# A change to a kernel

A Trainium2 kernel in raw Bass. Each change is traced through the code before it is run; then its result is given, and at the end why.

## The inputs

From the reference program:

~~~python
kernel_name = 'mk_cond_resid_d1_seqx_r4_ac04f9'
~~~

The reference program's inputs, by name, type and shape:

~~~text
x: float32 [32, 64, 1024]
cond_512: float32 [32, 128]
L0_cond_weights: float32 [4, 64, 64, 3]
L0_cond_biases: float32 [4, 64]
L0_cond_mod_w: float32 [4, 64, 128]
L0_cond_mod_b: float32 [4, 64]
~~~

## The kernel

This version passes the check below. Parts that the changes do not touch are left out, as marked.

~~~python
from contextlib import ExitStack
import concourse.bass as bass
from concourse import mybir
F32 = mybir.dt.float32
F32R = mybir.dt.float32r
ACT = mybir.ActivationFunctionType
ALU = mybir.AluOpType
AX_X = mybir.AxisListType.X
P = 128
PASSES = ((0, 0), (0, 1), (1, 0))
BLUR = (1, 3, 3, 1)
BLURS = (1, 6, 15, 20, 15, 6, 1)
EYES = (0, 3, 6, 15, 20)
V_S0, V_A0, V_B0, V_E1, V_E2, V_D3, V_C, V_SB1, V_SB2, NVEC = range(10)
def modulated_conv_kernel(nc, x, cond, weights, biases, mod_w, mod_b, out):
    B, C, L = x.shape
    LAYERS, _, _, K = weights.shape
    STYLE = cond.shape[1]
    PAIRS = B // 2
    HALF = L // 2
    SCALE2 = 1.0 / (C * K * K)
    SCALE = float(SCALE2 ** 0.5)
    EPS = 1e-8
    BP = B + 2
    XW = L + 12
    NXS = HALF + 6
    NJ = (HALF + 4) // 2
    NM = HALF - 2
    NR, NA, NF, NH = 3, 2, 5, 7
    EDGE = 3
    ctx = ExitStack()
    with ctx:
        def sb(name, shape, dt=F32):
            return ctx.enter_context(nc.sbuf_tensor(name, shape, dt))
        def ps(name, shape):
            return ctx.enter_context(nc.psum_tensor(name, shape, F32))
        def sem(name):
            return ctx.enter_context(nc.semaphore(name))
        def per_slot(make, name, *a):
            return [make(f"{name}{s}", *a) for s in range(2)]
        ident = sb("ident", [P, P])
        wn = sb("wn", [C, LAYERS, C, K])
        mwn = sb("mwn", [P, 2, STYLE])
        cn = sb("cn", [B, STYLE])
        bn = sb("bn", [LAYERS, 2, C])
        biases2 = sb("biases2", [P, 2, LAYERS])
        mbias, bias = biases2[:, 0], biases2[:, 1]
        mwT = sb("mwT", [P, LAYERS, 2, C])
        cT = sb("cT", [P, B])
        style = sb("style", [P, LAYERS, B])
        style2 = sb("style2", [P, LAYERS, B])
        wsq = sb("wsq", [C, LAYERS, C, K])
        wsum = sb("wsum", [C, LAYERS, C])
        wsumT = sb("wsumT", [C, LAYERS, 2, C])
# ... lines 55 to 59 left out
        vec = sb("vec", [P, NVEC, BP])
        eyes = sb("eyes", [C, len(EYES), C])
        F_st = sb("F_st", [P, NF, C])
        V_st = sb("V_st", [P, 2, P])
        V_hl = sb("V_hl", [P, 2, 2, P], F32R)
        G_mv = sb("G_mv", [P, NA, C])
        w0T = sb("w0T", [P, K, C])
        w0_st = sb("w0_st", [P, 2, P])
# ... lines 68 to 71 left out
        z_st = sb("z_st", [P, 3, P])
        o_st = sb("o_st", [P, 3, C])
        xe = sb("xe", [C, 2, B, 8])
        xse = sb("xse", [C, 2, B, 8])
        x0e = sb("x0e", [C, 2, B, 7])
        ye = sb("ye", [P, 2, B, 6])
        ze = sb("ze", [P, 2, B, 5])
# ... lines 79 to 81 left out
        xin = [per_slot(sb, f"xin{par}_", [P, XW]) for par in range(2)]
# ... lines 83 to 91 left out
        p_l0 = per_slot(ps, "p_l0", [P, 2, 512])
        p_out = per_slot(ps, "p_out", [P, 512])
        p_R = ps("p_R", [P, 512])
        p_H = ps("p_H", [P, 512])
        zeroed = sem("zeroed")
        ident_made = sem("ident_made")
        eyes_made = sem("eyes_made")
        w_loaded = sem("w_loaded")
        mw_loaded = sem("mw_loaded")
        cond_loaded = sem("cond_loaded")
        b_loaded = sem("b_loaded")
        e_loaded = sem("e_loaded")
        x_loaded = [per_slot(sem, f"x_loaded{par}_") for par in range(2)]
        put = {n: sem(f"put_{n}") for n in ("styleT", "w02T", "wsumT", "style", "demod", "FT", "oT",
                                            "x0e", "ye", "ze", "oe", "zc", "oc")}
        copied = {n: sem(f"copied_{n}") for n in ("styleT", "w0_st", "w0h", "G_mv", "F_st", "Vh", "w02T", "o_st")}
        made = {n: sem(f"made_{n}") for n in ("wsum", "wsumT", "style2", "dt", "s0", "vec", "V", "w0l", "y_st",
                                              "zc", "xse", "x0e", "ye", "ze", "yc", "c", "oe")}
        pool_step = sem("pool_step")
        dve_step = sem("dve_step")
        act_step = sem("act_step")
# ... lines 113 to 132 left out
        def wait(eng, s, value):
            if not isinstance(value, int) or value > 0:
                eng.wait_ge(s, value)
        def col(v, n, lo=0, hi=P):
            return vec[lo:hi, v, bass.ds(n, 1)]
        block = ctx.enter_context(nc.Block())
        @block.gpsimd
        def _(pool):
            pool.dma_start(cn[:], cond).then_inc(cond_loaded, 16)
            pool.dma_start(bn[:, 0, :], mod_b).then_inc(b_loaded, 16)
            pool.dma_start(bn[:, 1, :], biases).then_inc(b_loaded, 16)
            for par in range(2):
                for s in range(2):
                    pool.memset(xin[par][s][:, 0:2], 0.0).then_inc(zeroed, 1)
                    pool.memset(xin[par][s][:, L:XW], 0.0).then_inc(zeroed, 1)
            pool.memset(ident[:], 0.0).then_inc(zeroed, 1)
            pool.memset(eyes[:], 0.0).then_inc(zeroed, 1)
            pool.wait_ge(zeroed, 10)
            pool.affine_select(out=ident[:], in_=ident[:], compare_op=ALU.not_equal, fill=1.0, base=0,
                               pattern=[[-1, P]], channel_multiplier=1).then_inc(ident_made, 1)
            for e, v in enumerate(EYES[1:], 1):
                pool.affine_select(out=eyes[:, e], in_=eyes[:, e], compare_op=ALU.not_equal, fill=float(v), base=0,
                                   pattern=[[-1, C]], channel_multiplier=1).then_inc(eyes_made, 1)
            for t in (w0_st, vec, V_st, z_st, xe, x0e, ye, ze):
                pool.memset(t[:], 0.0).then_inc(zeroed, 1)
            pool.wait_ge(w_loaded, 16)
            pool.wait_ge(zeroed, 18)
            V = [wn[:, 2, :, K - 1 - b] for b in range(K)]
            for rows, places in ((0, ((0, 0, 0), (1, 0, 2), (1, C, 1))), (C, ((0, 0, 1), (0, C, 0), (1, C, 2)))):
                if rows:
                    pool.wait_ge(pool_step, 3)
                for st, cols, k in places:
                    pool.tensor_copy(V_st[rows:rows + C, st, cols:cols + C], V[k]).then_inc(pool_step, 1)
            pool.wait_ge(pool_step, 6)
            count = 18
            for s in range(2):
                for rows, block in ((slice(0, C), NH), (slice(C, P), 0)):
                    pool.wait_ge(zeroed, count)
                    pool.memset(H_st[s][rows, :, block, :].bitcast(F32), 0.0).then_inc(zeroed, 1)
                    count += 1
            pool.wait_ge(zeroed, count)
            pool.wait_ge(made["s0"], 1)
            pool.wait_ge(e_loaded, 32)
            for side in range(2):
                pool.tensor_tensor(xse[:, side], xe[:, side],
                                   vec[0:C, V_S0, 0:B].unsqueeze(2).to_broadcast([C, B, 8]), ALU.mult)\
                    .then_inc(made["xse"], 1)
            pool.wait_ge(made["oe"], 1)
            def put_edges(p):
                for s in range(2):
                    wait(pool, stored[s], 16 * p)
                    n = p * 2 + s
                    pool.tensor_copy(ot[s][:, 0:EDGE], oe[:, bass.ds(n, 1), 0, :].rearrange("c a n -> c (a n)"))\
                        .then_inc(edge_put[s], 1)
                    pool.tensor_copy(ot[s][:, L - EDGE:L], oe[:, bass.ds(n, 1), 1, :].rearrange("c a n -> c (a n)"))\
                        .then_inc(edge_put[s], 1)
            put_edges(0)
            with pool.Fori(1, PAIRS) as p:
                put_edges(p)
        @block.sync
        def _(sp):
            sp.dma_start(mwn[:], mod_w.rearrange("(t l) c s -> (l c) t s", t=2)).then_inc(mw_loaded, 16)
            sp.dma_start(wn[:], weights.rearrange("l o i k -> o l i k")).then_inc(w_loaded, 16)
            def load(s, p, par):
                n = p * 2 + s
                wait(sp, xl_made[s], p - 1)
                wait(sp, xr_made[s], p - 1)
                src = x[bass.ds(n, 1), :, :].rearrange("a c l -> (a c) l")
                sp.dma_start(xin[par][s][0:C, 2:2 + L], src).then_inc(x_loaded[par][s], 16)
                sp.dma_start(xin[par][s][C:P, 1:1 + L], src).then_inc(x_loaded[par][s], 16)
            def place_H(p):
                wait(sp, Hl_made, p + 1)
                wait(sp, main_done[1], p)
                sp.dma_start(H_st[1][0:C, :, 0:NH, :].bitcast(F32), H_hl[C:P].bitcast(F32)).then_inc(H_placed[1], 16)
                sp.dma_start(H_st[1][C:P, :, 1:NH + 1, :].bitcast(F32), H_hl[C:P].bitcast(F32)).then_inc(H_placed[1], 16)
            def store(s, p):
                n = p * 2 + s
                wait(sp, out_made[s], 2 * (p + 1))
                wait(sp, edge_put[s], 2 * (p + 1))
                dst = out[bass.ds(n, 1), :, :].rearrange("a c l -> (a c) l")
                sp.dma_start(dst, ot[s][:]).then_inc(stored[s], 16)
            sp.wait_ge(zeroed, 8)
            load(0, 0, 0)
            load(1, 0, 0)
            load(0, 1, 1)
            load(1, 1, 1)
            sp.wait_ge(zeroed, 15)
            sp.dma_start(xe[:, 0, :, 1:8], x[:, :, 0:7].rearrange("b c n -> c b n")).then_inc(e_loaded, 16)
            sp.dma_start(xe[:, 1, :, 0:7], x[:, :, L - 7:L].rearrange("b c n -> c b n")).then_inc(e_loaded, 16)
            place_H(0)
            def turn(p, par):
                load(0, p + 2, par)
                store(0, p)
                load(1, p + 2, par)
                place_H(p + 1)
                store(1, p)
            load(0, 2, 0)
            load(1, 2, 0)
            place_H(1)
            store(0, 0)
            store(1, 0)
            turn(1, 1)
            with sp.Fori(1, PAIRS // 2 - 1) as i:
                turn(i * 2, 0)
                turn(i * 2 + 1, 1)
            p = PAIRS - 2
            store(0, p)
            place_H(p + 1)
            store(1, p)
            for s in range(2):
                store(s, PAIRS - 1)
            for s in range(2):
                sp.wait_ge(stored[s], 16 * PAIRS)
        @block.tensor
        def _(pe):
            pe.wait_ge(ident_made, 1)
            pe.wait_ge(mw_loaded, 16)
            pe.wait_ge(cond_loaded, 16)
            for t in range(2):
                pe.transpose(p_l0[0][:, 0, t * P:(t + 1) * P], mwn[:, t, :], ident[:])
            pe.transpose(p_l0[0][:, 0, 2 * P:2 * P + B], cn[:], ident[0:B, 0:B]).then_inc(put["styleT"], 1)
            pe.wait_ge(b_loaded, 32)
            for j in range(2):
                b0 = LAYERS * B + j * LAYERS
                for h in range(2):
                    pe.matmul(p_l0[0][h * C:(h + 1) * C, 1, b0:b0 + LAYERS], bn[:, j, :], ident[0:LAYERS, 0:LAYERS],
                              start=True, stop=True)
            pe.wait_ge(copied["styleT"], 1)
            for l in range(LAYERS):
                ins = pe.matmul(p_l0[0][:, 1, l * B:(l + 1) * B], mwT[:, l].rearrange("p a c -> p (a c)"), cT[:],
                                start=True, stop=True)
            ins.then_inc(put["style"], 1)
            pe.wait_ge(w_loaded, 16)
            for l in (0, 2):
                for k in range(K):
                    c0 = (l // 2 * K + k) * C
                    for h in range(2):
                        ins = pe.matmul(p_out[0][h * C:(h + 1) * C, c0:c0 + C], wn[:, l, :, k], ident[0:C, 0:C],
                                        start=True, stop=True)
            pe.wait_ge(zeroed, 10)
            for h, block, k in ((0, 0, 2), (1, 0, None), (0, 1, 0), (1, 1, 1)):
                c0 = (2 * K + block) * C
                ins = pe.matmul(p_out[0][h * C:(h + 1) * C, c0:c0 + C], wn[:, 3, :, 0 if k is None else k],
                                eyes[:, 0] if k is None else ident[0:C, 0:C], start=True, stop=True)
            ins.then_inc(put["w02T"], 1)
            pe.wait_ge(made["wsum"], 1)
            for l in range(LAYERS):
                ins = pe.transpose(p_l0[1][0:C, 0, l * C:(l + 1) * C], wsum[:, l, :], ident[0:C, 0:C])
            ins.then_inc(put["wsumT"], 1)
            eye = {v: eyes[:, e] for e, v in enumerate(EYES)}
            eye[1] = ident[0:C, 0:C]
            def blurred(bank, layer, blur, stacks):
                for m in range(stacks):
                    for j in range(K):
                        for h in range(2):
                            c = 2 * m + h
                            terms = [(k, blur[c - k]) for k in range(K) if 0 <= c - k < len(blur)] or [(0, 0)]
                            if j < len(terms):
                                k, v = terms[j]
                                ins = pe.matmul(bank[h * C:(h + 1) * C, m * C:(m + 1) * C], wn[:, layer, :, k],
                                                eye[v], start=(j == 0), stop=(j == len(terms) - 1),
                                                skip_group_check=True)
                return ins
            pe.wait_ge(eyes_made, 4)
            blurred(p_out[1], 3, BLUR, 3).then_inc(put["oT"], 1)
            pe.wait_ge(made["wsumT"], 1)
            pe.wait_ge(made["style2"], 1)
            for l in range(LAYERS):
                ins = pe.matmul(p_l0[1][:, 1, l * B:(l + 1) * B], wsumT[:, l].rearrange("p a c -> p (a c)"),
                                style2[0:C, l, :], start=True, stop=True)
            ins.then_inc(put["demod"], 1)
            def compose_R(p):
                for s in range(2):
                    wait(pe, Al_made[s], p + 1)
                    wait(pe, R_evac[s], p)
                for q, (a, b) in enumerate(PASSES):
                    for st in range(2):
                        ins = pe.matmul(p_R[:, st * 2 * C:(st + NA) * 2 * C], V_hl[:, a, st, :],
                                        A_sb[:, b].rearrange("p a s c -> p (a s c)"),
                                        start=(q == 0 and st == 0), stop=(q == 2 and st == 1),
                                        skip_group_check=True)
                ins.then_inc(R_done, 1)
            def compose_H(p):
                wait(pe, Hl_made, p)
                wait(pe, R_evac[0], p + 1)
                wait(pe, R_evac[1], p + 1)
                for c in range(NF):
                    for s in range(2):
                        ins = pe.matmul(p_H[s * C:(s + 1) * C, c * C:(c + NR) * C], F_st[:, c, :],
                                        R_sb[s][:].rearrange("p a c -> p (a c)"), start=(c == 0), stop=(c == NF - 1),
                                        skip_group_check=True)
                ins.then_inc(H_done, 1)
            def layer0(s, p):
                wait(pe, xl_made[s], p + 1)
                wait(pe, x0_evac[s], p)
                for bank in range(2):
                    for q, (a, b) in enumerate(PASSES):
                        for st in range(2):
                            e0 = bank * NJ + st
                            ins = pe.matmul(p_l0[s][:, bank, 0:NJ], w0_hl[:, a, st, :], xs[s][:, b, e0:e0 + NJ],
                                            start=(q == 0 and st == 0), stop=(q == 2 and st == 1))
                ins.then_inc(l0_done[s], 1)
            def main(s, p):
                if s == 0:
                    wait(pe, H_placed[0], 2 * (p + 1))
                else:
                    wait(pe, H_placed[1], 32 * (p + 1))
                wait(pe, x0l_made[s], p + 1)
                wait(pe, out_made[s], 2 * p)
                for q, (a, b) in enumerate(PASSES):
                    for t in range(4):
                        blk = NH - 1 - 2 * t
                        ins = pe.matmul(p_out[s][:, 0:NM],
                                        H_st[s][:, a, blk:blk + 2, :].rearrange("p a c -> p (a c)"),
                                        x0[s][:, b, t:t + NM], start=(q == 0 and t == 0), stop=(q == 2 and t == 3))
                ins.then_inc(main_done[s], 1)
            pe.wait_ge(made["w0l"], 1)
            pe.wait_ge(made["style2"], 1)
            pe.wait_ge(copied["styleT"], 1)
            layer0(0, 0)
            pe.wait_ge(made["dt"], 1)
            layer0(1, 0)
            pe.wait_ge(made["V"], 1)
            compose_R(0)
            blurred(p_H, 1, BLURS, NF).then_inc(put["FT"], 1)
            pe.wait_ge(copied["w02T"], 1)
            pe.wait_ge(made["yc"], 1)
            for k in range(3):
                ins = pe.matmul(p_out[0][:, 0:B], z_st[:, k, :], yc[:], start=(k == 0), stop=(k == 2))
            ins.then_inc(put["zc"], 1)
            pe.wait_ge(copied["F_st"], 1)
            compose_H(0)
            compose_R(1)
            pe.wait_ge(made["zc"], 1)
            pe.wait_ge(copied["o_st"], 1)
            for k in range(3):
                ins = pe.matmul(p_out[1][0:C, 0:B], o_st[:, k, :], zc[:], start=(k == 0), stop=(k == 2))
            ins.then_inc(put["oc"], 1)
            layer0(0, 1)
            pe.wait_ge(zeroed, 22)
            p_e = p_l0[1][:, 0]
            def edge_x0():
                pe.wait_ge(made["xse"], 2)
                pe.wait_ge(x0_evac[1], 1)
                for k in range(K):
                    ins = pe.matmul(p_e[0:C, 0:2 * B * 6], w0T[0:C, k, :], xse[:, :, :, k:k + 6],
                                    start=(k == 0), stop=(k == K - 1))
                ins.then_inc(put["x0e"], 1)
            def edge_y():
                pe.wait_ge(made["x0e"], 1)
                pe.wait_ge(made["y_st"], 1)
                for k in range(K):
                    c = 4 - 2 * k
                    ins = pe.matmul(p_e[:, 0:2 * B * 5], y_st[:, c:c + 2, :].rearrange("p a c -> p (a c)"),
                                    x0e[:, :, :, k:k + 5], start=(k == 0), stop=(k == K - 1))
                ins.then_inc(put["ye"], 1)
            def edge_z():
                pe.wait_ge(made["ye"], 1)
                pe.wait_ge(Hl_made, 2)
                for k in range(3):
                    ins = pe.matmul(p_H[:, 0:2 * B * 4], z_st[:, k, :], ye[:, :, :, k:k + 4],
                                    start=(k == 0), stop=(k == 2))
                ins.then_inc(put["ze"], 1)
            def edge_out():
                pe.wait_ge(made["ze"], 1)
                for k in range(3):
                    ins = pe.matmul(p_H[0:C, 0:2 * B * EDGE], o_st[:, k, :], ze[:, :, :, k:k + EDGE],
                                    start=(k == 0), stop=(k == 2))
                ins.then_inc(put["oe"], 1)
            def turn(p):
                main(0, p)
                compose_R(p + 1)
                layer0(0, p + 1)
                compose_H(p + 1)
                main(1, p)
                layer0(1, p + 1)
# ... lines 409 to 411 left out
            edge_y()
            pe.wait_ge(made["c"], 1)
            main(1, 0)
            edge_z()
# ... lines 416 to 422 left out
        def _(act):
            def copy(o, a, signal=act_step):
                act.activation(o, a, ACT.Copy).then_inc(signal, 1)
            act.wait_ge(zeroed, 1)
            act.activation(sqrt_warm[:], xin[0][0][:, 0:1], ACT.Sqrt)
            act.wait_ge(put["styleT"], 1)
            copy(cT[:], p_l0[0][:, 0, 2 * P:2 * P + B])
            for h in range(2):
                copy(mwT[:, :, h, :], p_l0[0][:, 0, 0:2 * P].rearrange("p (l c) -> p l c", c=C),
                     copied["styleT"] if h else act_step)
            act.wait_ge(zeroed, 11)
            act.wait_ge(put["w02T"], 1)
            wT = p_out[0][:, 0:3 * C].rearrange("p (k c) -> p k c", c=C)
            copy(w0_st[0:C, 0, 0:C], wT[0:C, 0])
            copy(w0_st[C:P, 0, 0:C], wT[C:P, 1])
# ... lines 438 to 440 left out
            copy(w0_st[C:P, 1, C:P], wT[C:P, 2], copied["w0_st"])
            act.wait_ge(copied["w0_st"], 1)
            copy(w0_hl[:, 0], w0_st[:], copied["w0h"])
            def split_x(s, p, par, use):
                wait(act, x_loaded[par][s], 32 * (use + 1))
                wait(act, l0_done[s], p)
                act.activation(xs[s][:, 0, 0:NXS - 1], xin[par][s][:, 0:2 * NXS - 2:2], ACT.Copy,
                               scale=col(V_S0, p * 2 + s)).then_inc(xh_made[s], 1)
            def make_A(s, p):
                wait(act, R_done, p)
                act.activation(A_sb[:, 0, :, s], G_mv[:], ACT.Copy, scale=col(V_E2, p * 2 + s)).then_inc(Ah_made[s], 1)
            def evac_R(s, p):
                wait(act, R_done, p + 1)
                wait(act, H_done, p)
                act.activation(R_sb[s][:], p_R[:, 0:NR * 2 * C].rearrange("p (a s c) -> p a s c", s=2, c=C)[:, :, s],
                               ACT.Copy, scale=col(V_E1, p * 2 + s)).then_inc(R_evac[s], 1)
            def evac_x0(s, p):
                wait(act, l0_done[s], p + 1)
                wait(act, x0l_made[s], p)
                n = p * 2 + s
                act.activation(x0f[s][:], p_l0[s][:, :, 0:NJ], ACT.Identity, scale=col(V_A0, n),
                               bias=col(V_B0, n)).then_inc(x0_evac[s], 1)
            def evac_H(p):
                wait(act, H_done, p + 1)
                wait(act, H_placed[0], 2 * p)
                wait(act, H_placed[1], 32 * p)
                act.activation(H_hl[:, 0], p_H[:, 0:NH * C].rearrange("p (a c) -> p a c", c=C), ACT.Copy)\
                   .then_inc(Hh_made, 1)
            def residual(s, p, par):
                wait(act, out_made[s], 2 * (p - 1))
                act.activation(xr[par][s][:], xin[par][s][0:C, 2:2 + L], ACT.Identity, bias=col(V_C, p * 2 + s, 0, C))\
                   .then_inc(xr_made[s], 1)
            act.wait_ge(made["s0"], 1)
            split_x(0, 0, 0, 0)
            split_x(1, 0, 0, 0)
            copy(G_mv[:], p_out[0][:, 2 * K * C:(2 * K + NA) * C].rearrange("p (a c) -> p a c", c=C), copied["G_mv"])
            act.wait_ge(put["oT"], 1)
            act.activation(o_st[:], p_out[1][:, 0:3 * C].rearrange("p (a c) -> p a c", c=C), ACT.Copy,
                           scale=0.125).then_inc(copied["o_st"], 1)
            act.wait_ge(made["dt"], 1)
            act.activation(dq[:], dt_[:], ACT.Sqrt).then_inc(sqrt_done, 1)
            act.wait_ge(pool_step, 6)
            copy(V_hl[:, 0], V_st[:], copied["Vh"])
            act.wait_ge(zeroed, 14)
            copy(w0T[:], wT)
            w2T = p_out[0][:, 3 * C:6 * C].rearrange("p (k c) -> p k c", c=C)
            copy(z_st[C:P, 0, 0:C], w2T[C:P, 0])
            copy(z_st[0:C, 1, 0:C], w2T[0:C, 1])
            copy(z_st[0:C, 1, C:P], w2T[0:C, 0])
            copy(z_st[C:P, 1, 0:C], w2T[C:P, 2])
            copy(z_st[C:P, 1, C:P], w2T[C:P, 1])
            copy(z_st[0:C, 2, C:P], w2T[0:C, 2], copied["w02T"])
            act.wait_ge(made["vec"], 1)
            act.wait_ge(copied["G_mv"], 1)
            make_A(0, 0)
            make_A(1, 0)
            evac_x0(0, 0)
            evac_R(0, 0)
            evac_R(1, 0)
            make_A(0, 1)
            make_A(1, 1)
            act.wait_ge(put["FT"], 1)
            act.activation(F_st[:], p_H[:, 0:NF * C].rearrange("p (a c) -> p a c", c=C), ACT.Copy,
                           scale=1.0 / 32).then_inc(copied["F_st"], 1)
            evac_x0(1, 0)
            split_x(0, 1, 1, 0)
# ... lines 507 to 512 left out
            split_x(1, 1, 1, 0)
            act.wait_ge(made["c"], 1)
            residual(0, 0, 0)
            residual(1, 0, 0)
# ... lines 517 to 520 left out
            def turn(p, par, use):
                split_x(0, p + 1, 1 - par, use)
                evac_R(0, p + 1)
                evac_R(1, p + 1)
                make_A(0, p + 2)
                make_A(1, p + 2)
                evac_x0(0, p + 1)
                split_x(1, p + 1, 1 - par, use)
                residual(0, p + 1, 1 - par)
                evac_H(p + 1)
                residual(1, p + 1, 1 - par)
                evac_x0(1, p + 1)
# ... lines 533 to 536 left out
        def _(dve):
            n_step = [0]
            def step(ins, name=None):
                if name:
                    ins.then_inc(made[name], 1)
                    last[0] = (made[name], 1)
                else:
                    n_step[0] += 1
                    ins.then_inc(dve_step, 1)
                    last[0] = (dve_step, n_step[0])
            last = [None]
            def then():
                dve.wait_ge(*last[0])
            def tt(o, a, b, op, name=None):
                step(dve.tensor_tensor(o, a, b, op), name)
            def ts(o, a, s1, s2=None, op0=ALU.mult, op1=ALU.bypass, name=None):
                if s2 is None:
                    step(dve.tensor_scalar(o, a, s1, None, op0), name)
                else:
                    step(dve.tensor_scalar(o, a, s1, s2, op0, op1), name)
            def stt(o, a, s1, b, op0, op1, name=None):
                step(dve.scalar_tensor_tensor(out=o, in0=a, scalar=s1, in1=b, op0=op0, op1=op1), name)
            dve.wait_ge(w_loaded, 16)
            tt(wsq[:], wn[:], wn[:], ALU.mult)
            then()
            step(dve.tensor_reduce(wsum[:], wsq[:], AX_X, ALU.add), "wsum")
            dve.wait_ge(put["style"], 1)
            dve.wait_ge(zeroed, 12)
            ts(biases2[:].rearrange("p j l -> p (j l)"), p_l0[0][:, 1, LAYERS * B:LAYERS * (B + 2)], 1.0)
            then()
            tt(style[:], p_l0[0][:, 1, 0:LAYERS * B].rearrange("p (l b) -> p l b", b=B),
# ... lines 568 to 570 left out
            tt(style2[:], style[:], style[:], ALU.mult, "style2")
            dve.wait_ge(put["wsumT"], 1)
            for h in range(2):
                ts(wsumT[:, :, h, :], p_l0[1][0:C, 0, 0:LAYERS * C].rearrange("p (l c) -> p l c", c=C), 1.0,
                   name="wsumT" if h else None)
            def make_A(s, p):
                wait(dve, Ah_made[s], p + 1)
                dve.scalar_tensor_tensor(out=A_sb[:, 1, :, s], in0=G_mv[:], scalar=col(V_E2, p * 2 + s),
                                         in1=A_sb[:, 0, :, s].bitcast(F32), op0=ALU.mult, op1=ALU.subtract)\
                    .then_inc(Al_made[s], 1)
            def split_x(s, p, par):
                wait(dve, xh_made[s], p + 1)
                dve.scalar_tensor_tensor(out=xs[s][:, 1, 0:NXS - 1], in0=xin[par][s][:, 0:2 * NXS - 2:2],
                                         scalar=col(V_S0, p * 2 + s), in1=xs[s][:, 0, 0:NXS - 1].bitcast(F32),
                                         op0=ALU.mult, op1=ALU.subtract).then_inc(xl_made[s], 1)
            def split_x0(s, p):
                wait(dve, x0_evac[s], p + 1)
                wait(dve, main_done[s], p)
                src = x0f[s][:].rearrange("p a j -> p (a j)")
                dve.tensor_copy(x0[s][:, 0, :], src).then_inc(x0h_made[s], 1)
                dve.wait_ge(x0h_made[s], p + 1)
                dve.tensor_tensor(x0[s][:, 1, :], src, x0[s][:, 0, :].bitcast(F32), ALU.subtract)\
                    .then_inc(x0l_made[s], 1)
            def evac_H(p):
                wait(dve, Hh_made, p + 1)
                dve.tensor_tensor(H_hl[:, 1], p_H[:, 0:NH * C].rearrange("p (a c) -> p a c", c=C),
                                  H_hl[:, 0].bitcast(F32), ALU.subtract).then_inc(Hl_made, 1)
                dve.wait_ge(Hl_made, p + 1)
                wait(dve, main_done[0], p)
                for h in range(2):
                    dve.tensor_copy(H_st[0][h * C:(h + 1) * C, :, h:h + NH, :], H_hl[0:C].bitcast(F32))\
                       .then_inc(H_placed[0], 1)
            def finish(s, p, par):
                wait(dve, main_done[s], p + 1)
                wait(dve, xr_made[s], p + 1)
                wait(dve, stored[s], 16 * p)
                n = p * 2 + s
                k = NM - 1
                for h, (m0, c0) in enumerate(((1, EDGE + 1), (0, EDGE))):
                    cols = slice(c0, c0 + 2 * k - 1, 2)
                    dve.scalar_tensor_tensor(out=ot[s][:, cols], in0=p_out[s][h * C:(h + 1) * C, m0:m0 + k],
                                             scalar=col(V_D3, n, h * C, (h + 1) * C), in1=xr[par][s][:, cols],
                                             op0=ALU.mult, op1=ALU.add).then_inc(out_made[s], 1)
            dve.wait_ge(copied["w0h"], 1)
            tt(w0_hl[:, 1], w0_st[:], w0_hl[:, 0].bitcast(F32), ALU.subtract, "w0l")
            split_x(0, 0, 0)
            split_x(1, 0, 0)
            dve.wait_ge(put["demod"], 1)
            ts(dt_[:], p_l0[1][:, 1, 0:LAYERS * B].rearrange("p (l b) -> p l b", b=B), SCALE2, EPS,
               ALU.mult, ALU.add, "dt")
            dve.wait_ge(sqrt_done, 1)
            step(dve.reciprocal(dr[:], dq[:]))
            then()
            tt(da[:], dr[:], dr[:], ALU.mult)
# ... lines 625 to 634 left out
            ts(vec[:, V_B0, 0:B], dm[:, 1, :], bias[:, 0:1], name="vec")
            dve.wait_ge(copied["Vh"], 1)
            tt(V_hl[:, 1], V_st[:], V_hl[:, 0].bitcast(F32), ALU.subtract, "V")
            make_A(0, 0)
# ... lines 639 to 648 left out
            def bc(v, rows, width):
                return vec[rows, v, 0:B].unsqueeze(2).to_broadcast([rows.stop - rows.start, B, width])
            lo, all_ = slice(0, C), slice(0, P)
            split_x(0, 1, 1)
            dve.wait_ge(put["zc"], 1)
            tt(zc[:], p_out[0][:, 0:B], vec[:, V_E2, 0:B], ALU.mult)
            then()
            tt(zc[:], zc[:], vec[:, V_SB2, 0:B], ALU.add, "zc")
            evac_H(0)
            dve.wait_ge(put["oc"], 1)
            tt(vec[0:C, V_C, 0:B], p_out[1][0:C, 0:B], vec[0:C, V_D3, 0:B], ALU.mult)
            then()
# ... lines 661 to 672 left out
            tt(u[3], u[3], w[0], ALU.add)
            then()
            ts(y_st[:], u_st[:], 0.25, name="y_st")
            dve.wait_ge(zeroed, 18)
            def edge(dst, src, rows, width, scale, offset, name, times=1.0):
                d = [dst[:, side, :, 1 - side:1 - side + width] for side in range(2)]
                for side in range(2):
                    a = src[rows, side * B * width:(side + 1) * B * width].rearrange("p (b n) -> p b n", n=width)
                    tt(d[side], a, bc(scale, rows, width), ALU.mult)
                then()
                for side in range(2):
                    stt(d[side], bc(offset, rows, width), times, d[side], ALU.mult, ALU.add,
                        name if side and name else None)
            p_e = p_l0[1][:, 0]
            def edge_x0():
                dve.wait_ge(put["x0e"], 1)
                edge(x0e, p_e, lo, 6, V_A0, V_B0, "x0e")
            def edge_y():
                dve.wait_ge(put["ye"], 1)
                edge(ye, p_e, all_, 5, V_E1, V_SB1, None, 2.0)
                then()
                stt(ye[0:C, 0, :, 1], vec[0:C, V_SB1, 0:B], -0.25, ye[0:C, 0, :, 1], ALU.mult, ALU.add)
                stt(ye[C:P, 1, :, 4], vec[C:P, V_SB1, 0:B], -0.25, ye[C:P, 1, :, 4], ALU.mult, ALU.add, "ye")
            def edge_z():
                dve.wait_ge(put["ze"], 1)
                edge(ze, p_H, all_, 4, V_E2, V_SB2, "ze")
            def edge_out():
                dve.wait_ge(put["oe"], 1)
                for op in range(3):
                    for side in range(2):
                        d = oe[:, :, side, :]
                        if op == 0:
                            a = p_H[0:C, side * B * EDGE:(side + 1) * B * EDGE]
                            tt(d, a.rearrange("p (b n) -> p b n", n=EDGE), bc(V_D3, lo, EDGE), ALU.mult)
                        elif op == 1:
                            ts(d, d, bias[0:C, 3:4], op0=ALU.add)
                        else:
                            first = 4 if side else 1
                            tt(d, d, xe[:, side, :, first:first + EDGE], ALU.add, "oe" if side else None)
                    if op < 2:
                        then()
            def turn(p, par):
                split_x(0, p + 1, 1 - par)
                finish(0, p, par)
                make_A(0, p + 2)
                make_A(1, p + 2)
                split_x(1, p + 1, 1 - par)
                split_x0(0, p + 1)
                evac_H(p + 1)
                finish(1, p, par)
                split_x0(1, p + 1)
# ... lines 724 to 740 left out
_INS = ["x", "cond_512", "L0_cond_weights", "L0_cond_biases", "L0_cond_mod_w", "L0_cond_mod_b"]
def kernel(**inputs):
# ... lines 743 to 748 left out
    for name in _INS:
        a = _np.ascontiguousarray(inputs[name])
        arrays[f"in_{name}_dram"] = a
        args.append(nc.dram_tensor(f"in_{name}_dram", a.shape, _mybir.dt.from_np(a.dtype), kind="ExternalInput").ap())
    shape = inputs["x"].shape
    args.append(nc.dram_tensor("out_0_dram", shape, _mybir.dt.float32, kind="ExternalOutput").ap())
# ... lines 755 to 758 left out
~~~

## The check

Each version is built for the chip and then run in the instruction-level simulator with its race detector on. The run must end, and the outputs must be finite and agree with the reference within bounds. A version can fail by a data race, a semaphore race, a deadlock, NaN or inf, wrong values, a read of memory that it has not written, or a refusal by the build. The simulator fills memory that was never written with NaN and refuses most reads of bytes that still belong to an earlier tile.

## Change 1, to the kernel above

~~~diff
--- before.py
+++ after.py
@@ -93,6 +93,7 @@
         p_out = per_slot(ps, "p_out", [P, 512])
         p_R = ps("p_R", [P, 512])
         p_H = ps("p_H", [P, 512])
+        padded = sem("padded")
         zeroed = sem("zeroed")
         ident_made = sem("ident_made")
         eyes_made = sem("eyes_made")
@@ -102,7 +103,7 @@
         b_loaded = sem("b_loaded")
         e_loaded = sem("e_loaded")
         x_loaded = [per_slot(sem, f"x_loaded{par}_") for par in range(2)]
-        put = {n: sem(f"put_{n}") for n in ("styleT", "w02T", "wsumT", "style", "demod", "FT", "oT",
+        put = {n: sem(f"put_{n}") for n in ("styleT", "w0T", "w2T", "wsumT", "style", "demod", "GT", "FT", "oT",
                                             "x0e", "ye", "ze", "oe", "zc", "oc")}
         copied = {n: sem(f"copied_{n}") for n in ("styleT", "w0_st", "w0h", "G_mv", "F_st", "Vh", "w02T", "o_st")}
         made = {n: sem(f"made_{n}") for n in ("wsum", "wsumT", "style2", "dt", "s0", "vec", "V", "w0l", "y_st",
@@ -138,25 +139,19 @@
         block = ctx.enter_context(nc.Block())
         @block.gpsimd
         def _(pool):
-            pool.dma_start(cn[:], cond).then_inc(cond_loaded, 16)
-            pool.dma_start(bn[:, 0, :], mod_b).then_inc(b_loaded, 16)
-            pool.dma_start(bn[:, 1, :], biases).then_inc(b_loaded, 16)
-            for par in range(2):
-                for s in range(2):
-                    pool.memset(xin[par][s][:, 0:2], 0.0).then_inc(zeroed, 1)
-                    pool.memset(xin[par][s][:, L:XW], 0.0).then_inc(zeroed, 1)
             pool.memset(ident[:], 0.0).then_inc(zeroed, 1)
             pool.memset(eyes[:], 0.0).then_inc(zeroed, 1)
-            pool.wait_ge(zeroed, 10)
+            pool.wait_ge(zeroed, 2)
             pool.affine_select(out=ident[:], in_=ident[:], compare_op=ALU.not_equal, fill=1.0, base=0,
                                pattern=[[-1, P]], channel_multiplier=1).then_inc(ident_made, 1)
             for e, v in enumerate(EYES[1:], 1):
                 pool.affine_select(out=eyes[:, e], in_=eyes[:, e], compare_op=ALU.not_equal, fill=float(v), base=0,
                                    pattern=[[-1, C]], channel_multiplier=1).then_inc(eyes_made, 1)
-            for t in (w0_st, vec, V_st, z_st, xe, x0e, ye, ze):
+            for t in (z_st, xe, x0e, ye, ze):
                 pool.memset(t[:], 0.0).then_inc(zeroed, 1)
             pool.wait_ge(w_loaded, 16)
-            pool.wait_ge(zeroed, 18)
+            pool.wait_ge(zeroed, 7)
+            pool.wait_ge(padded, 11)
             V = [wn[:, 2, :, K - 1 - b] for b in range(K)]
             for rows, places in ((0, ((0, 0, 0), (1, 0, 2), (1, C, 1))), (C, ((0, 0, 1), (0, C, 0), (1, C, 2)))):
                 if rows:
@@ -164,7 +159,7 @@
                 for st, cols, k in places:
                     pool.tensor_copy(V_st[rows:rows + C, st, cols:cols + C], V[k]).then_inc(pool_step, 1)
             pool.wait_ge(pool_step, 6)
-            count = 18
+            count = 7
             for s in range(2):
                 for rows, block in ((slice(0, C), NH), (slice(C, P), 0)):
                     pool.wait_ge(zeroed, count)
@@ -211,12 +206,12 @@
                 wait(sp, edge_put[s], 2 * (p + 1))
                 dst = out[bass.ds(n, 1), :, :].rearrange("a c l -> (a c) l")
                 sp.dma_start(dst, ot[s][:]).then_inc(stored[s], 16)
-            sp.wait_ge(zeroed, 8)
+            sp.wait_ge(padded, 8)
             load(0, 0, 0)
             load(1, 0, 0)
             load(0, 1, 1)
             load(1, 1, 1)
-            sp.wait_ge(zeroed, 15)
+            sp.wait_ge(zeroed, 4)
             sp.dma_start(xe[:, 0, :, 1:8], x[:, :, 0:7].rearrange("b c n -> c b n")).then_inc(e_loaded, 16)
             sp.dma_start(xe[:, 1, :, 0:7], x[:, :, L - 7:L].rearrange("b c n -> c b n")).then_inc(e_loaded, 16)
             place_H(0)
@@ -251,37 +246,43 @@
             for t in range(2):
                 pe.transpose(p_l0[0][:, 0, t * P:(t + 1) * P], mwn[:, t, :], ident[:])
             pe.transpose(p_l0[0][:, 0, 2 * P:2 * P + B], cn[:], ident[0:B, 0:B]).then_inc(put["styleT"], 1)
+            pe.wait_ge(copied["styleT"], 1)
+            for l in range(LAYERS):
+                ins = pe.matmul(p_l0[0][:, 1, l * B:(l + 1) * B], mwT[:, l].rearrange("p a c -> p (a c)"), cT[:],
+                                start=True, stop=True)
             pe.wait_ge(b_loaded, 32)
             for j in range(2):
                 b0 = LAYERS * B + j * LAYERS
                 for h in range(2):
-                    pe.matmul(p_l0[0][h * C:(h + 1) * C, 1, b0:b0 + LAYERS], bn[:, j, :], ident[0:LAYERS, 0:LAYERS],
-                              start=True, stop=True)
-            pe.wait_ge(copied["styleT"], 1)
-            for l in range(LAYERS):
-                ins = pe.matmul(p_l0[0][:, 1, l * B:(l + 1) * B], mwT[:, l].rearrange("p a c -> p (a c)"), cT[:],
-                                start=True, stop=True)
+                    ins = pe.matmul(p_l0[0][h * C:(h + 1) * C, 1, b0:b0 + LAYERS], bn[:, j, :],
+                                    ident[0:LAYERS, 0:LAYERS], start=True, stop=True)
             ins.then_inc(put["style"], 1)
-            pe.wait_ge(w_loaded, 16)
-            for l in (0, 2):
-                for k in range(K):
-                    c0 = (l // 2 * K + k) * C
-                    for h in range(2):
-                        ins = pe.matmul(p_out[0][h * C:(h + 1) * C, c0:c0 + C], wn[:, l, :, k], ident[0:C, 0:C],
-                                        start=True, stop=True)
-            pe.wait_ge(zeroed, 10)
-            for h, block, k in ((0, 0, 2), (1, 0, None), (0, 1, 0), (1, 1, 1)):
-                c0 = (2 * K + block) * C
-                ins = pe.matmul(p_out[0][h * C:(h + 1) * C, c0:c0 + C], wn[:, 3, :, 0 if k is None else k],
-                                eyes[:, 0] if k is None else ident[0:C, 0:C], start=True, stop=True)
-            ins.then_inc(put["w02T"], 1)
             pe.wait_ge(made["wsum"], 1)
             for l in range(LAYERS):
                 ins = pe.transpose(p_l0[1][0:C, 0, l * C:(l + 1) * C], wsum[:, l, :], ident[0:C, 0:C])
             ins.then_inc(put["wsumT"], 1)
+            def taps_transposed(l, c0):
+                for k in range(K):
+                    for h in range(2):
+                        ins = pe.matmul(p_out[0][h * C:(h + 1) * C, c0 + k * C:c0 + (k + 1) * C], wn[:, l, :, k],
+                                        ident[0:C, 0:C], start=True, stop=True)
+                return ins
+            taps_transposed(0, 0).then_inc(put["w0T"], 1)
+            pe.wait_ge(made["wsumT"], 1)
+            pe.wait_ge(made["style2"], 1)
+            for l in range(LAYERS):
+                ins = pe.matmul(p_l0[1][:, 1, l * B:(l + 1) * B], wsumT[:, l].rearrange("p a c -> p (a c)"),
+                                style2[0:C, l, :], start=True, stop=True)
+            ins.then_inc(put["demod"], 1)
+            pe.wait_ge(zeroed, 2)
+            for h, block, k in ((0, 0, 2), (1, 0, None), (0, 1, 0), (1, 1, 1)):
+                c0 = block * C
+                ins = pe.matmul(p_out[1][h * C:(h + 1) * C, c0:c0 + C], wn[:, 3, :, 0 if k is None else k],
+                                eyes[:, 0] if k is None else ident[0:C, 0:C], start=True, stop=True)
+            ins.then_inc(put["GT"], 1)
             eye = {v: eyes[:, e] for e, v in enumerate(EYES)}
             eye[1] = ident[0:C, 0:C]
-            def blurred(bank, layer, blur, stacks):
+            def blurred(bank, first, layer, blur, stacks):
                 for m in range(stacks):
                     for j in range(K):
                         for h in range(2):
@@ -289,18 +290,10 @@
                             terms = [(k, blur[c - k]) for k in range(K) if 0 <= c - k < len(blur)] or [(0, 0)]
                             if j < len(terms):
                                 k, v = terms[j]
-                                ins = pe.matmul(bank[h * C:(h + 1) * C, m * C:(m + 1) * C], wn[:, layer, :, k],
+                                ins = pe.matmul(bank[h * C:(h + 1) * C, (first + m) * C:(first + m + 1) * C], wn[:, layer, :, k],
                                                 eye[v], start=(j == 0), stop=(j == len(terms) - 1),
                                                 skip_group_check=True)
                 return ins
-            pe.wait_ge(eyes_made, 4)
-            blurred(p_out[1], 3, BLUR, 3).then_inc(put["oT"], 1)
-            pe.wait_ge(made["wsumT"], 1)
-            pe.wait_ge(made["style2"], 1)
-            for l in range(LAYERS):
-                ins = pe.matmul(p_l0[1][:, 1, l * B:(l + 1) * B], wsumT[:, l].rearrange("p a c -> p (a c)"),
-                                style2[0:C, l, :], start=True, stop=True)
-            ins.then_inc(put["demod"], 1)
             def compose_R(p):
                 for s in range(2):
                     wait(pe, Al_made[s], p + 1)
@@ -352,9 +345,12 @@
             layer0(0, 0)
             pe.wait_ge(made["dt"], 1)
             layer0(1, 0)
+            taps_transposed(2, K * C).then_inc(put["w2T"], 1)
+            pe.wait_ge(eyes_made, 4)
+            blurred(p_out[1], NA, 3, BLUR, 3).then_inc(put["oT"], 1)
             pe.wait_ge(made["V"], 1)
             compose_R(0)
-            blurred(p_H, 1, BLURS, NF).then_inc(put["FT"], 1)
+            blurred(p_H, 0, 1, BLURS, NF).then_inc(put["FT"], 1)
             pe.wait_ge(copied["w02T"], 1)
             pe.wait_ge(made["yc"], 1)
             for k in range(3):
@@ -369,14 +365,16 @@
                 ins = pe.matmul(p_out[1][0:C, 0:B], o_st[:, k, :], zc[:], start=(k == 0), stop=(k == 2))
             ins.then_inc(put["oc"], 1)
             layer0(0, 1)
-            pe.wait_ge(zeroed, 22)
+            pe.wait_ge(zeroed, 11)
             p_e = p_l0[1][:, 0]
             def edge_x0():
                 pe.wait_ge(made["xse"], 2)
                 pe.wait_ge(x0_evac[1], 1)
                 for k in range(K):
-                    ins = pe.matmul(p_e[0:C, 0:2 * B * 6], w0T[0:C, k, :], xse[:, :, :, k:k + 6],
-                                    start=(k == 0), stop=(k == K - 1))
+                    for side in range(2):
+                        ins = pe.matmul(p_e[side * C:(side + 1) * C, 0:B * 6], w0T[0:C, k, :],
+                                        xse[:, side, :, k:k + 6], start=(k == 0), stop=(k == K - 1),
+                                        skip_group_check=True)
                 ins.then_inc(put["x0e"], 1)
             def edge_y():
                 pe.wait_ge(made["x0e"], 1)
@@ -396,8 +394,10 @@
             def edge_out():
                 pe.wait_ge(made["ze"], 1)
                 for k in range(3):
-                    ins = pe.matmul(p_H[0:C, 0:2 * B * EDGE], o_st[:, k, :], ze[:, :, :, k:k + EDGE],
-                                    start=(k == 0), stop=(k == 2))
+                    for side in range(2):
+                        ins = pe.matmul(p_H[side * C:(side + 1) * C, 0:B * EDGE], o_st[:, k, :],
+                                        ze[:, side, :, k:k + EDGE], start=(k == 0), stop=(k == 2),
+                                        skip_group_check=True)
                 ins.then_inc(put["oe"], 1)
             def turn(p):
                 main(0, p)
@@ -423,15 +423,18 @@
         def _(act):
             def copy(o, a, signal=act_step):
                 act.activation(o, a, ACT.Copy).then_inc(signal, 1)
-            act.wait_ge(zeroed, 1)
+            act.dma_start(cn[:], cond).then_inc(cond_loaded, 16)
+            act.dma_start(bn[:, 0, :], mod_b).then_inc(b_loaded, 16)
+            act.dma_start(bn[:, 1, :], biases).then_inc(b_loaded, 16)
+            act.wait_ge(padded, 1)
             act.activation(sqrt_warm[:], xin[0][0][:, 0:1], ACT.Sqrt)
             act.wait_ge(put["styleT"], 1)
             copy(cT[:], p_l0[0][:, 0, 2 * P:2 * P + B])
             for h in range(2):
                 copy(mwT[:, :, h, :], p_l0[0][:, 0, 0:2 * P].rearrange("p (l c) -> p l c", c=C),
                      copied["styleT"] if h else act_step)
-            act.wait_ge(zeroed, 11)
-            act.wait_ge(put["w02T"], 1)
+            act.wait_ge(padded, 9)
+            act.wait_ge(put["w0T"], 1)
             wT = p_out[0][:, 0:3 * C].rearrange("p (k c) -> p k c", c=C)
             copy(w0_st[0:C, 0, 0:C], wT[0:C, 0])
             copy(w0_st[C:P, 0, 0:C], wT[C:P, 1])
@@ -473,16 +476,20 @@
             act.wait_ge(made["s0"], 1)
             split_x(0, 0, 0, 0)
             split_x(1, 0, 0, 0)
-            copy(G_mv[:], p_out[0][:, 2 * K * C:(2 * K + NA) * C].rearrange("p (a c) -> p a c", c=C), copied["G_mv"])
-            act.wait_ge(put["oT"], 1)
-            act.activation(o_st[:], p_out[1][:, 0:3 * C].rearrange("p (a c) -> p a c", c=C), ACT.Copy,
-                           scale=0.125).then_inc(copied["o_st"], 1)
+            act.wait_ge(put["GT"], 1)
+            copy(G_mv[:], p_out[1][:, 0:NA * C].rearrange("p (a c) -> p a c", c=C), copied["G_mv"])
             act.wait_ge(made["dt"], 1)
             act.activation(dq[:], dt_[:], ACT.Sqrt).then_inc(sqrt_done, 1)
             act.wait_ge(pool_step, 6)
             copy(V_hl[:, 0], V_st[:], copied["Vh"])
-            act.wait_ge(zeroed, 14)
+            act.wait_ge(made["vec"], 1)
+            act.wait_ge(copied["G_mv"], 1)
+            make_A(0, 0)
+            make_A(1, 0)
+            evac_x0(0, 0)
+            act.wait_ge(zeroed, 3)
             copy(w0T[:], wT)
+            act.wait_ge(put["w2T"], 1)
             w2T = p_out[0][:, 3 * C:6 * C].rearrange("p (k c) -> p k c", c=C)
             copy(z_st[C:P, 0, 0:C], w2T[C:P, 0])
             copy(z_st[0:C, 1, 0:C], w2T[0:C, 1])
@@ -490,11 +497,9 @@
             copy(z_st[C:P, 1, 0:C], w2T[C:P, 2])
             copy(z_st[C:P, 1, C:P], w2T[C:P, 1])
             copy(z_st[0:C, 2, C:P], w2T[0:C, 2], copied["w02T"])
-            act.wait_ge(made["vec"], 1)
-            act.wait_ge(copied["G_mv"], 1)
-            make_A(0, 0)
-            make_A(1, 0)
-            evac_x0(0, 0)
+            act.wait_ge(put["oT"], 1)
+            act.activation(o_st[:], p_out[1][:, NA * C:(NA + 3) * C].rearrange("p (a c) -> p a c", c=C), ACT.Copy,
+                           scale=0.125).then_inc(copied["o_st"], 1)
             evac_R(0, 0)
             evac_R(1, 0)
             make_A(0, 1)
@@ -556,12 +561,18 @@
                     step(dve.tensor_scalar(o, a, s1, s2, op0, op1), name)
             def stt(o, a, s1, b, op0, op1, name=None):
                 step(dve.scalar_tensor_tensor(out=o, in0=a, scalar=s1, in1=b, op0=op0, op1=op1), name)
+            for par in range(2):
+                for s in range(2):
+                    dve.memset(xin[par][s][:, 0:2], 0.0).then_inc(padded, 1)
+                    dve.memset(xin[par][s][:, L:XW], 0.0).then_inc(padded, 1)
+            for t in (w0_st, vec, V_st):
+                dve.memset(t[:], 0.0).then_inc(padded, 1)
             dve.wait_ge(w_loaded, 16)
             tt(wsq[:], wn[:], wn[:], ALU.mult)
             then()
             step(dve.tensor_reduce(wsum[:], wsq[:], AX_X, ALU.add), "wsum")
             dve.wait_ge(put["style"], 1)
-            dve.wait_ge(zeroed, 12)
+            dve.wait_ge(padded, 10)
             ts(biases2[:].rearrange("p j l -> p (j l)"), p_l0[0][:, 1, LAYERS * B:LAYERS * (B + 2)], 1.0)
             then()
             tt(style[:], p_l0[0][:, 1, 0:LAYERS * B].rearrange("p (l b) -> p l b", b=B),
@@ -614,10 +625,10 @@
             dve.wait_ge(copied["w0h"], 1)
             tt(w0_hl[:, 1], w0_st[:], w0_hl[:, 0].bitcast(F32), ALU.subtract, "w0l")
             split_x(0, 0, 0)
-            split_x(1, 0, 0)
             dve.wait_ge(put["demod"], 1)
             ts(dt_[:], p_l0[1][:, 1, 0:LAYERS * B].rearrange("p (l b) -> p l b", b=B), SCALE2, EPS,
                ALU.mult, ALU.add, "dt")
+            split_x(1, 0, 0)
             dve.wait_ge(sqrt_done, 1)
             step(dve.reciprocal(dr[:], dq[:]))
             then()
@@ -673,37 +684,41 @@
             tt(u[3], u[3], w[0], ALU.add)
             then()
             ts(y_st[:], u_st[:], 0.25, name="y_st")
-            dve.wait_ge(zeroed, 18)
+            dve.wait_ge(zeroed, 7)
             def edge(dst, src, rows, width, scale, offset, name, times=1.0):
                 d = [dst[:, side, :, 1 - side:1 - side + width] for side in range(2)]
                 for side in range(2):
-                    a = src[rows, side * B * width:(side + 1) * B * width].rearrange("p (b n) -> p b n", n=width)
-                    tt(d[side], a, bc(scale, rows, width), ALU.mult)
+                    tt(d[side], src(side, width), bc(scale, rows, width), ALU.mult)
                 then()
                 for side in range(2):
                     stt(d[side], bc(offset, rows, width), times, d[side], ALU.mult, ALU.add,
                         name if side and name else None)
+            def one_after_the_other(bank):
+                return lambda side, width: bank[:, side * B * width:(side + 1) * B * width]\
+                    .rearrange("p (b n) -> p b n", n=width)
+            def one_below_the_other(bank):
+                return lambda side, width: bank[side * C:(side + 1) * C, 0:B * width]\
+                    .rearrange("p (b n) -> p b n", n=width)
             p_e = p_l0[1][:, 0]
             def edge_x0():
                 dve.wait_ge(put["x0e"], 1)
-                edge(x0e, p_e, lo, 6, V_A0, V_B0, "x0e")
+                edge(x0e, one_below_the_other(p_e), lo, 6, V_A0, V_B0, "x0e")
             def edge_y():
                 dve.wait_ge(put["ye"], 1)
-                edge(ye, p_e, all_, 5, V_E1, V_SB1, None, 2.0)
+                edge(ye, one_after_the_other(p_e), all_, 5, V_E1, V_SB1, None, 2.0)
                 then()
                 stt(ye[0:C, 0, :, 1], vec[0:C, V_SB1, 0:B], -0.25, ye[0:C, 0, :, 1], ALU.mult, ALU.add)
                 stt(ye[C:P, 1, :, 4], vec[C:P, V_SB1, 0:B], -0.25, ye[C:P, 1, :, 4], ALU.mult, ALU.add, "ye")
             def edge_z():
                 dve.wait_ge(put["ze"], 1)
-                edge(ze, p_H, all_, 4, V_E2, V_SB2, "ze")
+                edge(ze, one_after_the_other(p_H), all_, 4, V_E2, V_SB2, "ze")
             def edge_out():
                 dve.wait_ge(put["oe"], 1)
                 for op in range(3):
                     for side in range(2):
                         d = oe[:, :, side, :]
                         if op == 0:
-                            a = p_H[0:C, side * B * EDGE:(side + 1) * B * EDGE]
-                            tt(d, a.rearrange("p (b n) -> p b n", n=EDGE), bc(V_D3, lo, EDGE), ALU.mult)
+                            tt(d, one_below_the_other(p_H)(side, EDGE), bc(V_D3, lo, EDGE), ALU.mult)
                         elif op == 1:
                             ts(d, d, bias[0:C, 3:4], op0=ALU.add)
                         else:
~~~

### Trace

1. The diff, in order.
 - New semaphore `padded`; `put["w02T"]` becomes `w0T` and `w2T`; `GT` is added.
 - Pool drops three DMAs, the xin pad memsets and the memsets of `w0_st`, `vec` and `V_st`; its `zeroed` counts shrink.
 - SP waits `padded` 8 and `zeroed` 4.
 - PE issues the bias matmuls after the style matmuls (`p_l0[0]` bank 1); layer 0 taps go to `p_out[0]`, G blocks to `p_out[1]`, demod comes earlier; `blurred` gains `first`.
 - PE issues layer 2 taps (`p_out[0]`) and oT (`p_out[1]`, column NA*C) after `layer0(1, 0)`.
 - `edge_x0` and `edge_out` write one side per partition half.
 - ACT issues the three DMAs, waits on `padded`, reads G from `p_out[1]`, and moves the `w0T`, `z_st` and `o_st` copies later.
 - DVE does the pad memsets, moves `split_x(1, 0, 0)` after dt, and reads the edge results by half.

2. Counts on `zeroed`: ident 1, eyes 2, z_st 3, xe 4, x0e 5, ye 6, ze 7, then four H_st memsets to 11. The users are affine_select at 2, ACT's z_st at 3, SP's xe at 4, DVE's edges at 7 and PE's main at 11. `count = 7` climbs 7, 8, 9, 10, 11. Every wait covers its buffer.

3. Counts on `padded`: xin pads 1 to 8, w0_st 9, vec 10, V_st 11. SP's loads overlap the pad columns (`2:2 + L` and `1:1 + L` against `L:XW`), and `sp.wait_ge(padded, 8)` puts them after all eight. `sqrt_warm` reads column 0 of `xin[0][0]`, which the first memset wrote and no load touches. ACT's w0_st copies wait 9, DVE's vec writes wait 10, and Pool's V_st copies wait 11. Each is closed by its own wait.

4. The moved DMAs. `cn` and `bn` are plain copies, legal on the ACT queue. PE waits `cond_loaded` 16 before transposing cn, and `b_loaded` 32, the full total of two DMAs, before reading bn. No partial count is used.

5. Does the new order deadlock? PE reaches demod after `made["wsumT"]` and `made["style2"]`. DVE makes style2 from `put["style"]` and wsumT from `put["wsumT"]`, both issued earlier on PE. DVE's `w0l` needs ACT's `w0h`, which needs `put["w0T"]`, issued before PE waits on wsumT. `layer0(1, 0)` needs `xl_made[1]`, which now follows dt; dt needs demod, already issued. ACT waits on vec before the z_st copies, and vec needs `sqrt_done`, signalled earlier on ACT. ACT then waits w2T and oT, which PE issues before it waits on `made["V"]`. No cycle appears among the printed waits; lines 625 to 634 and 639 to 648 are left out.

6. The edge halves. The x0e matmuls put side 0 on partitions 0:C and side 1 on C:2C, in different quadrants (C is 64, as 2C fills P). The Trainium skill's PSUM page says `first_mm` clears the bank only on the quadrants written, so the interleaved groups for k = 0, 1, 2 do not erase each other. DVE reads one PSUM tensor at partitions 64 to 127 and one SBUF tensor at 0 to 63; the two-SBUF-input quadrant concern does not involve a PSUM operand. `one_below_the_other` matches in both places, and `edge_y` and `edge_z` keep the side-by-side layout. Values hold.

7. Values of the moved blocks. G sits at `p_out[1]` columns 0:NA*C, oT at NA*C to (NA+3)*C, 6*64 = 384 columns in all, inside 512. w2T at 3C:6C of `p_out[0]` is read at 3C:6C. The data bytes are disjoint, and `start=True` clears only bits, so nothing stored is lost.

8. Are PE's late writes ordered against ACT's reads of the same banks? Take `p_out[1]`. ACT runs `split_x(1, 0, 0, 0)`, waits `put["GT"]`, then `copy(G_mv[:], p_out[1][:, 0:NA * C]...)`, signalling `copied["G_mv"]`. PE later runs `blurred(p_out[1], NA, 3, BLUR, 3)`. PE's waits before it are w0l, style2, styleT, `xl_made[0]`, dt, `xl_made[1]` and `eyes_made` 4. The latest ACT event these imply is `xh_made[1]`, from the split just before the G copy. Nothing on PE waits for `copied["G_mv"]`. So an ACT read and a PE write of one bank, all four quadrants, are unordered, though their columns differ.

9. The same for `p_out[0]`. ACT's `copy(w0T[:], wT)` reads columns 0:3C on all partitions, after `made["vec"]` and `evac_x0(0, 0)`. PE's `taps_transposed(2, K * C)` follows `layer0(1, 0)`. Does any wait put one first? ACT waits `put["w2T"]` only after the w0T copy, so the write is not forced first. PE's first wait covering that copy is `copied["w02T"]`, after the taps, so the read is not forced first either. The earlier w0_st copies are ordered, through w0h and w0l; the w0T copy is not.
 Timing here is close: once l0_done[0] and vec allow it, ACT moves to w0T while PE does layer0(1, 0) and then the taps.

10. Did the earlier code close these? There all writes of `p_out[0]` preceded `put["w02T"]`, before any ACT read, and oT was alone in `p_out[1]` before its copy. The split removed both orders. The PSUM page states that accesses by two engines to one bank and quadrant collide even at disjoint columns, and that guarding must go by bank and quadrant.

11. Weighing. Counts, layouts, DMAs and waits close. What remains is two unordered same-bank pairs: the G copy against oT in `p_out[1]`, and the w0T copy against the layer 2 taps in `p_out[0]`. Neither overwrites data, so no wrong values follow from byte overlap; the forecast failure is a reported bank conflict. Doubt remains because the columns are disjoint and the actual overlap depends on schedule.

Verdict before the run: it fails with a data race (chance of passing: 35 in 100).

### Result

The version failed with a data race.

~~~text
PsumBankConflict: PSUM bank conflict (core 0): Activation READ(p_out0) and the earlier PE WRITE(p_out0) both use PSUM bank 4, partitions 0-31, and nothing orders them: the earlier instruction is PE instruction #58 and engine Activation is only synchronized with PE instructions through #41.
Prior Instruction I-393 :  PE Matmult out=[dt.float32@p_out0_set+320:[[512, 64], [1, 64]]] in=[dt.float32@ident_set:[[128, 64], [1, 64]], dt.float32@wn_set+386:[[768, 64], [3, 64]]] start_tensor_calc=True stop_tensor_calc=True tile_size=(64, 64) tile_position=(0, 0) 
Current Instruction I-735 : ACT Activation wait:S[zeroed]>=3 out=[dt.float32@w0T_set:[[192, 128], [1, 192]]] in=[dt.float32@p_out0_set:[[512, 128], [1, 192]], 0, 1, 0] func=ActivationFunctionType.Copy  update:S[act_step]++1
~~~

## Trying a fix

Step 9 found this pair: ACT's I-735 (`w0T` copy) reads `p_out0`, bank 4, after PE #58 (`taps_transposed(2, ...)`), with ACT synchronized only through #41. PE needs a wait covering this read and step 8's G copy; `x0_evac[0]` covers both once the `w0T` copy precedes it.

~~~diff
--- before.py
+++ after.py
@@ -346,4 +346,5 @@
             pe.wait_ge(made["dt"], 1)
             layer0(1, 0)
+            pe.wait_ge(x0_evac[0], 1)
             taps_transposed(2, K * C).then_inc(put["w2T"], 1)
             pe.wait_ge(eyes_made, 4)
@@ -487,7 +488,7 @@
             make_A(0, 0)
             make_A(1, 0)
+            copy(w0T[:], wT)
             evac_x0(0, 0)
             act.wait_ge(zeroed, 3)
-            copy(w0T[:], wT)
             act.wait_ge(put["w2T"], 1)
             w2T = p_out[0][:, 3 * C:6 * C].rearrange("p (k c) -> p k c", c=C)
~~~

ACT signals `x0_evac[0]` after the G and `w0T` copies, so PE's wait puts both reads before the layer 2 taps and oT. The evacuation needs `l0_done[0]` and `made["vec"]`, whose printed prerequisites PE issues earlier, so no deadlock is expected. No count changes, and the second increment of `x0_evac[0]` follows `layer0(0, 1)`, after this wait. The remaining risk is a fault hidden behind the first, such as one in the edge halves or left-out lines. Chance of passing: 87 in 100.

The patched version passed the check.

The pass confirms that the conflict on `p_out0` is gone and no other is reported; the patched version was not run on a chip. The patch cures the fault: the wait orders both ACT reads before PE's writes, the unreported G pair by code alone. It orders a little more than the fault asks: the taps also wait for `evac_x0(0, 0)`, which reads `p_l0[0]`, and oT for the `w0T` copy. A wait on PE is not the only cure: moving the `w0T` copy behind ACT's `put["w2T"]` wait would order the reported pair the other way, by the code; that was not run.

## Why change 1 failed

The deciding rule is the message's and the Trainium skill's PSUM page: bank and quadrant, not columns. In the first kernel both tap sets and G preceded `put["w02T"]`, which ACT awaited before reading; oT had `p_out[1]` to itself until its copy. The page measures `PSUM_COLLISION` and wrong reads when such accesses overlap, so a run on a chip could go wrong; whether these two overlap there was not measured.

The trace in hindsight. Step 9 found the reported pair and step 10 named the lost order.

Step 2's list of users is incomplete: PE also waits `zeroed` 2 before it reads `eyes[:, 0]` for G, and that count covers the memset of `eyes`.

Step 7 is false: "6*64 = 384 columns in all". `NR, NA, NF, NH = 3, 2, 5, 7` gives NA = 2, so G and oT take 5·64 = 320 columns; the fit still holds.

Step 10 is too wide in "all writes of `p_out[0]` preceded `put["w02T"]`": the setup taps and G did, while the later `z_st` matmuls and `main` did not.

Step 11's doubt about disjoint columns is settled by the message. Step 5 noted that lines 625 to 634 and 639 to 648 are left out; the first of these ranges lies on the path to `vec`, and so to the new wait.

To carry over. When PE's writes into one PSUM bank are split into an early and a late group, check that every other engine's access to the same bank and quadrant is ordered before or after the late writes, even at disjoint columns.
